# A change to a kernel

A Trainium2 kernel in raw Bass. Each change is traced through the code before it is run; then its result is given, and at the end why.

## The inputs

From the reference program:

~~~python
kernel_name = 'mk_cond_seq_d2_seqx_r8_9f6b7b'
~~~

The reference program's inputs, by name, type and shape:

~~~text
x: float32 [128, 32, 128]
cond_1024: float32 [128, 128]
L0_cond_Wqkv: float32 [128, 384]
L0_cond_bqkv: float32 [384]
L0_cond_Wproj: float32 [128, 128]
L0_cond_bproj: float32 [128]
L0_cond_W1: float32 [128, 512]
L0_cond_b1: float32 [512]
L0_cond_W2: float32 [512, 128]
L0_cond_b2: float32 [128]
L0_cond_Wt: float32 [128, 768]
L0_cond_bt: float32 [768]
L0_cond_g1: float32 [128]
L0_cond_be1: float32 [128]
L0_cond_g2: float32 [128]
L0_cond_be2: float32 [128]
L1_cond_norm1_w: float32 [128]
L1_cond_film1_w: float32 [128, 256]
L1_cond_film1_b: float32 [256]
L1_cond_q_w: float32 [128, 128]
L1_cond_q_b: float32 [128]
L1_cond_k_w: float32 [128, 128]
L1_cond_k_b: float32 [128]
L1_cond_v_w: float32 [128, 128]
L1_cond_v_b: float32 [128]
L1_cond_proj_w: float32 [128, 128]
L1_cond_proj_b: float32 [128]
L1_cond_norm2_w: float32 [128]
L1_cond_film2_w: float32 [128, 256]
L1_cond_film2_b: float32 [256]
L1_cond_mlp_w1: float32 [128, 512]
L1_cond_mlp_b1: float32 [512]
L1_cond_mlp_w2: float32 [512, 128]
L1_cond_mlp_b2: float32 [128]
~~~

## The kernel

This version passes the check below. Parts that the changes do not touch are left out, as marked.

~~~python
from contextlib import ExitStack
import concourse.bass as bass
from concourse import mybir
F32 = mybir.dt.float32
ALU = mybir.AluOpType
ACT = mybir.ActivationFunctionType
AX_X = mybir.AxisListType.X
P = 128
D = 128
NB = 128
L = 32
H, HD = 16, 8
FF = 512
NC = FF // P
TB = P // L
NT = NB * L // P
TG = 4
NG = NT // TG
GB = TG * TB
GN = TG * P
HQ = 4
VW = HD + 1
OW = H * VW
SCALE0 = HD ** -0.5
# ... lines 25 to 28 left out
W_AT, W_ALL = {}, 0
for _name, _n in W_NAMES:
    W_AT[_name] = (W_ALL, _n)
# ... lines 32 to 34 left out
C_AT, C_ALL = {}, 0
# ... lines 36 to 38 left out
R_NAMES = ["gate0", "gate1", "bproj0", "b2_0", "bproj1", "b2_1"]
def build(nc, x, cond, weights, columns, rows, out):
    with ExitStack() as ctx:
        def sb(name, shape):
            return ctx.enter_context(nc.sbuf_tensor(name, shape, F32))
        def sem(name):
            return ctx.enter_context(nc.semaphore(name))
        gates_d = nc.dram_tensor("gates_scratch", [NB, 2 * D], F32, kind="Internal").ap()
        values_d = nc.dram_tensor("values_scratch", [2, GN, OW], F32, kind="Internal").ap()
        X = sb("X", [P, NT, D])
        gate = sb("gate", [P, NT, 2 * D])
# ... lines 50 to 56 stand in the diff
        gate_b = sb("gate_b", [NB, 2 * D])
        vT, wvp, bcol = sb("vT", [D, D]), sb("wvp", [D, D]), sb("bcol", [D, 2, D])
        q_bias, k_bias, r_sums, r_mask = sb("q_bias", [D, 1]), sb("k_bias", [D, HQ]), sb("r_sums", [D, H]), sb("r_mask", [D, HQ])
        ident, mask, minus_half = (
            sb("ident", [P, P]), sb("mask", [P, P]), sb("minus_half", [P, TG]))
# ... lines 62 to 66 left out
        hA, h = sb("hA", [P, 2, GN]), sb("h", [P, 2, GN])
        Qs = sb("Qs", [P, 2, GN])
        Vs = sb("Vs", [P, 2, TG * OW])
        Qx = sb("Qx", [P, 2, GB, HQ, L])
# ... lines 71 to 92 stand in the diff
        xhat_ready, hT_ready, hA_ready, h_ready = (
            sem(n) for n in ("xhat_ready", "hT_ready", "hA_ready", "h_ready"))
        gb_ready, xg_ready, y_ready, y_used, x_updated = (
            sem(n) for n in ("gb_ready", "xg_ready", "y_ready", "y_used", "x_updated"))
        qkv_ready, qkv_moved, kx_ready = sem("qkv_ready"), sem("qkv_moved"), sem("kx_ready")
# ... lines 98 to 105 stand in the diff
                             "p1T_moved", "rden1_ready"))
        u_ready, g_ready = sem("u_ready"), sem("g_ready")
        out_done = sem("out_done")
        def w(name, i=0, n=D):
            at = W_AT[name][0] + i * n
            return W[:, at:at + n]
        def c(name, i=0):
            at = C_AT[name][0] + i
            return col[:, at:at + 1]
        def r(name):
            return row[:, R_NAMES.index(name), :]
        def by_tile(ap):
            return ap.rearrange("p (t d) -> p t d", t=TG)
        def by_seq(ap):
            return ap.rearrange("p (b t) -> p b t", t=L)
# ... lines 121 to 133 stand in the diff
                return slice(g * TG, (g + 1) * TG)
            return bass.ds(((gg) % NG) * TG, TG)
        def x_tile(gg, t):
            if isinstance(gg, int):
# ... lines 138 to 146 left out
        @block.sync
        def _(sp):
# ... lines 149 to 183 stand in the diff
            sp.wait_ge(out_done, 16 * NG)
        @block.gpsimd
        def _(pool):
# ... lines 187 to 191 left out
            def power(gg, p):
                pool.wait_ge(v_ready, gg + 1)
                wait(pool, xhat_ready, gg - 1)
                pool.tensor_tensor(rstd[:, p, :], v_sb[:, p, :], minus_half[:, :], ALU.pow).then_inc(pool_chain, 1)
                pool.wait_ge(pool_chain, gg + 2)
                pool.tensor_tensor(shift[:, p, :], mk[:, p, :], rstd[:, p, :], ALU.mult).then_inc(rstd_ready, 1)
            def add_shift(gg, p, phase=0, g=-1):
                pool.wait_ge(hA_ready, gg + 1)
                if phase == 0:
                    wait(pool, qkv_ready, 3 * (g + 1))
                elif phase == 2:
                    pool.wait_ge(qkv1_ready, 3 * (g + 1))
                else:
# ... lines 205 to 255 stand in the diff
            def link(ins):
                links[0] += 1
                ins.then_inc(dve_pre, 1)
                dve.wait_ge(dve_pre, links[0])
# ... lines 260 to 265 left out
            dve.memset(Vs[:, :, :], 1.0)
            link(dve.memset(mask[:, :], OFF_BLOCK))
# ... lines 268 to 277 stand in the diff
                last.then_inc(mv_done, 1)
                dve.wait_ge(mv_done, gg + 1)
                wait(dve, rstd_ready, gg - 1)
# ... lines 281 to 286 left out
            def modulate(gg, p, stats_of=None):
                if stats_of is not None:
                    dve.wait_ge(stats_done, stats_of + 1)
                dve.wait_ge(hT_ready, gg + 1)
                wait(dve, h_ready, gg - 1)
                dve.tensor_tensor(by_seq(hA[:, p, :]), by_seq(hT_ps[:, :]),
                                  A[:, seqs(gg)].unsqueeze(2).broadcast_to([P, GB, L]), ALU.mult).then_inc(hA_ready, 1)
            def update(phase, g, p):
# ... lines 295 to 300 left out
                if phase < 2:
                    dve.wait_ge(x_updated, gg + 1)
                    dve.tensor_tensor(by_tile(yG[:, :]), by_tile(y_ps[:, :]), gate[:, x_group(g), D * phase:D * (phase + 1)],
                                      ALU.mult).then_inc(y_used, 1)
                elif phase == 2:
                    dve.wait_ge(xg_ready, gg + 1)
# ... lines 307 to 339 stand in the diff
                dve.tensor_tensor(by_tile(Ss[:, p, :]), by_tile(bank[7][:, :]),
                                  mask[:, :].unsqueeze(1).broadcast_to([P, TG, P]), ALU.add).then_inc(s1_masked, 1)
                dve.wait_ge(s1_masked, g + 1)
                dve.tensor_reduce(max1[:, :], by_tile(Ss[:, p, :]), AX_X, ALU.max).then_inc(max1_ready, 1)
                dve.wait_ge(max1_ready, g + 1)
                dve.tensor_scalar(nmax1[:, p, :], max1[:, :], -SCALE1, None, ALU.mult).then_inc(sm1_ready, 1)
            def first_stats(gg):
                dve.wait_ge(x_in[gg], 16)
# ... lines 348 to 425 stand in the diff
                        aggregate(gg + 3, 1 - p)
                    elif g < 6:
                        modulate(gg + 2, p)
                    if isinstance(g, int) and g == 0:
                        update(phase - 1, 7, 1)
                    else:
# ... lines 432 to 460 stand in the diff
                for t in range(TG):
                    last = act.activation(xhat[:, p, P * t:P * (t + 1)], X[:, x_tile(gg, t), :], ACT.Identity,
                                          bias=shift[:, p, t:t + 1], scale=rstd[:, p, t:t + 1])
                last.then_inc(xhat_ready, 1)
            def move_q(g, p, k):
                act.wait_ge(qkv_ready, 3 * g + 1)
                wait(act, q_spread[p], 16 * HQ * k)
                act.activation(Qs[:, p, :], bank[2][:, :], ACT.Identity, bias=q_bias[:, :], scale=SCALE0).then_inc(qkv_moved, 1)
# ... lines 469 to 475 left out
            def move_v(g, p, k):
                act.wait_ge(qkv_ready, 3 * g + 3)
                wait(act, v_stored[p], 16 * k)
                vs = Vs[:, p, :].rearrange("p (n w) -> p n w", w=VW)
                act.activation(vs[:, :, 0:HD], bank[2][:, :].rearrange("p (n d) -> p n d", d=HD),
                               ACT.Copy).then_inc(qkv_moved, 1)
            def exps(g, t):
                tile = 4 * g + t
# ... lines 484 to 489 stand in the diff
            def gelus(m, p):
                for n in range(NC):
                    act.wait_ge(u_ready, NC * m + n + 1)
                    bias = c("b1_0" if m_layer[0] == 0 else "b1_1", n)
                    act.activation(gT[:, p, n, :], bank[2 + n][:, :], ACT.Gelu, bias=bias).then_inc(g_ready, 1)
# ... lines 495 to 525 stand in the diff
                    m = (phase // 2) * NG + g
                    if isinstance(g, int) and g == 0 and phase == 3:
# ... lines 528 to 547 left out
            def move_qkv1(g, p, which):
# ... lines 549 to 553 left out
                else:
                    act.activation(Vs[:, p, 0:GN], bank[4][:, :], ACT.Copy).then_inc(qkv1_moved, 1)
            def attention1(g, p):
                first = isinstance(g, int) and g == 0
# ... lines 558 to 596 stand in the diff
                wait(pe, qkv_moved, 2 * g)
                pe.matmul(bank[2][:, :], w("Wqkv", 0), h[:, p, :], start=True, stop=True).then_inc(qkv_ready, 1)
# ... lines 599 to 601 left out
            def values0(g, p):
                pe.wait_ge(qkv_moved, 2 * g + 1)
                for t in range(TG):
                    last = pe.matmul(bank[2][:, P * t:P * (t + 1)], h[:, p, P * t:P * (t + 1)], w("Wqkv", 2),
                                     start=True, stop=True)
# ... lines 607 to 613 stand in the diff
                                     start=True, stop=True)
                last.then_inc(s_ready, 1)
# ... lines 616 to 633 left out
            def project0(g, p):
                pe.wait_ge(ot_moved, g + 1)
                for t in range(TG):
                    last = pe.matmul(y_ps[:, P * t:P * (t + 1)], OTs[:, p, P * t:P * (t + 1)], w("Wproj"),
# ... lines 638 to 645 stand in the diff
            pe.matmul(bank[5][:, 3 * D:4 * D], bcol[:, 1, :], w("proj1"), start=True, stop=True).then_inc(fold_ready, 1)
            pe.wait_ge(q_spread[0], 16 * HQ)
            pe.wait_ge(kx_ready, HQ)
# ... lines 649 to 686 stand in the diff
                for n in range(NC):
                    wait(pe, g_ready, NC * (m - 1) + n + 1)
# ... lines 689 to 702 left out
            def qkv1(g, p):
# ... lines 704 to 707 left out
                for t in range(TG):
                    last = pe.matmul(bank[4][:, P * t:P * (t + 1)], h[:, p, P * t:P * (t + 1)], wvp[:, :],
# ... lines 710 to 716 stand in the diff
                last.then_inc(s1_ready, 1)
# ... lines 718 to 722 left out
            def values1(g, p):
                pe.wait_ge(p1T_moved, g + 1)
                pe.wait_ge(x_updated, 2 * NG + g + 1)
                for t in range(TG):
                    at = slice(P * t, P * (t + 1))
                    last = pe.matmul(y_ps[:, at], PT[:, p, at], Vs[:, p, at], start=True, stop=True)
                last.then_inc(y_ready, 1)
            def mlp(phase):
                def step(g, p):
# ... lines 732 to 738 stand in the diff
                    if first and phase == 3:
                        probs_T(7, 1)
                    if phase < 3 or not isinstance(g, int) or g < 6:
# ... lines 742 to 744 left out
                    elif phase == 1:
                        project0(7, 1)
                    else:
# ... lines 748 to 769 stand in the diff
           L1_cond_norm1_w, L1_cond_film1_w, L1_cond_film1_b, L1_cond_q_w, L1_cond_q_b, L1_cond_k_w, L1_cond_k_b,
# ... lines 771 to 781 left out
    bt = np.asarray(L0_cond_bt).reshape(6, D)
# ... lines 783 to 805 left out
~~~

## The check

Each version is built for the chip and then run in the instruction-level simulator with its race detector on. The run must end, and the outputs must be finite and agree with the reference within bounds. A version can fail by a data race, a semaphore race, a deadlock, NaN or inf, wrong values, a read of memory that it has not written, or a refusal by the build. The simulator fills memory that was never written with NaN and refuses most reads of bytes that still belong to an earlier tile.

## Change 1, to the kernel above

~~~diff
--- before.py
+++ after.py
@@ -50,7 +50,7 @@
         W = sb("W", [P, W_ALL])
         col = sb("col", [P, C_ALL])
         row = sb("row", [P, len(R_NAMES), D])
-        c_tok, e_tok, s_tok = sb("c_tok", [NB, D]), sb("e_tok", [NB, D]), sb("s_tok", [NB, D])
+        c_tok, eT, warm = sb("c_tok", [NB, D]), sb("eT", [D, NB]), sb("warm", [P, 1])
         cT, sT = sb("cT", [D, NB]), sb("sT", [D, NB])
         A, B = sb("A", [D, 4 * NB]), sb("B", [D, 4 * NB])
         t_mul, one_plus = sb("t_mul", [D, NB]), sb("one_plus", [D, 8])
@@ -71,22 +71,24 @@
         Kx = sb("Kx", [P, 2, HQ, GN])
         Vx = sb("Vx", [P, 2, GB, HQ, HQ * VW])
         smax = sb("smax", [P, 2, TB * HQ])
+        Sc = sb("Sc", [P, GN])
         Ss, St = sb("Ss", [P, 2, GN]), sb("St", [P, 2, GN])
         PT = sb("PT", [P, TG, GN])
         rden, On, OTs = sb("rden", [P, 2 * H]), sb("On", [P, 2, GN]), sb("OTs", [P, 2, GN])
-        xg, yG, gb = sb("xg", [P, GN]), sb("yG", [P, GN]), sb("gb", [P, GN])
+        xg, yG, gb = sb("xg", [P, 2, GN]), sb("yG", [P, GN]), sb("gb", [P, GN])
         max1, nmax1 = sb("max1", [P, TG]), sb("nmax1", [P, 2, TG])
         den1, rden1 = sb("den1", [P, 2, TG]), sb("rden1", [P, TG])
         gT = Qx[:, :, :, :, :].rearrange("p v (n b) a t -> p v n (b a t)", n=NC)
         bank = [ctx.enter_context(nc.psum_tensor(f"bank{i}", [P, 512], F32)) for i in range(8)]
         hT_ps, y_ps = bank[0], bank[1]
         x_in = [sem(f"x_in{i}") for i in range(5)]
-        cond_in, col_in, wt_in, wrest_in, wmlp_in = (sem(n) for n in ("cond_in", "col_in", "wt_in", "wrest_in", "wmlp_in"))
+        cond_in, col_in, row_in, wt_in, wrest_in, wmlp_in = (sem(n) for n in ("cond_in", "col_in", "row_in", "wt_in", "wrest_in", "wmlp_in"))
         consts_ready, zeros_ready = sem("consts_ready"), sem("zeros_ready")
-        exp_c, silu_ready, dve_pre = sem("exp_c"), sem("silu_ready"), sem("dve_pre")
+        exp_c, dve_pre, bias_ready = sem("exp_c"), sem("dve_pre"), sem("bias_ready")
         condT_ready = sem("condT_ready")
         film_ready, gate_ready, ab_ready = sem("film_ready"), sem("gate_ready"), sem("ab_ready")
-        gates_stored, gates_in = sem("gates_stored"), sem("gates_in")
+        gates_stored = sem("gates_stored")
+        gates_in = [sem(f"gates_in{i}") for i in range(2)]
         fold_ready, fold_copied, rows_ready = sem("fold_ready"), sem("fold_copied"), sem("rows_ready")
         stats_done, mv_done, v_ready, rstd_ready = sem("stats_done"), sem("mv_done"), sem("v_ready"), sem("rstd_ready")
         pool_chain, dve_chain = sem("pool_chain"), sem("dve_chain")
@@ -98,8 +100,10 @@
         q_spread = [sem(f"q_spread{i}") for i in range(2)]
         v_stored = [sem(f"v_stored{i}") for i in range(2)]
         v_spread = [sem(f"v_spread{i}") for i in range(2)]
-        s_ready, smax_ready, s_used, st_ready, pt_ready, pv_done = (
-            sem(n) for n in ("s_ready", "smax_ready", "s_used", "st_ready", "pt_ready", "pv_done"))
+        s_copied = sem("s_copied")
+        s_ready, smax_ready, st_ready, pt_ready, pv_done = (
+            sem(n) for n in ("s_ready", "smax_ready", "st_ready", "pt_ready", "pv_done"))
+        s_used = [sem(f"s_used{i}") for i in range(2)]
         rden_ready, o_used, ot_ready, ot_moved = (sem(n) for n in ("rden_ready", "o_used", "ot_ready", "ot_moved"))
         qkv1_ready, qkv1_moved, s1_ready, s1_masked, max1_ready, sm1_ready, p1_ready, p1T_ready, p1T_moved, rden1_ready = (
             sem(n) for n in ("qkv1_ready", "qkv1_moved", "s1_ready", "s1_masked", "max1_ready", "sm1_ready", "p1_ready", "p1T_ready",
@@ -121,13 +125,16 @@
         def wait(eng, s, n):
             if not isinstance(n, int) or n > 0:
                 eng.wait_ge(s, n)
-        def group_steps(eng, step, last_loop=6):
-            step(0, 0)
-            with eng.Fori(0, last_loop // 2) as i:
-                step(i * 2 + 1, 1)
-                step(i * 2 + 2, 0)
-            for g in range(last_loop + 1, NG):
+        def group_steps(eng, step, first=1, turns=3):
+            for g in range(first):
                 step(g, g % 2)
+            with eng.Fori(0, turns) as i:
+                step(i * 2 + first, first % 2)
+                step(i * 2 + first + 1, (first + 1) % 2)
+            for g in range(first + 2 * turns, NG):
+                step(g, g % 2)
+        def known(g, low, high):
+            return not isinstance(g, int) or low <= g < high
         def x_group(gg):
             if isinstance(gg, int):
                 g = gg % NG
@@ -149,35 +156,51 @@
             xv = x.rearrange("(i p) d -> p i d", p=P)
             ov = out.rearrange("(i p) d -> p i d", p=P)
             sp.dma_start(c_tok[:, :], cond).then_inc(cond_in, 16)
-            for g in range(4):
+            sp.dma_start(X[:, 0:TG, :], xv[:, 0:TG, :]).then_inc(x_in[0], 16)
+            lo, hi = W_AT["Wt"][0], W_AT["Wproj"][0]
+            sp.dma_start(W[:, lo:hi], weights[:, lo:hi]).then_inc(wt_in, 16)
+            for g in range(1, 4):
                 sp.dma_start(X[:, TG * g:TG * (g + 1), :], xv[:, TG * g:TG * (g + 1), :]).then_inc(x_in[g], 16)
             sp.dma_start(X[:, 4 * TG:, :], xv[:, 4 * TG:, :]).then_inc(x_in[4], 16)
-            sp.wait_ge(gate_ready, 1)
-            sp.dma_start(gates_d, gate_b[:, :]).then_inc(gates_stored, 16)
-            sp.wait_ge(gates_stored, 16)
-            src = gates_d.rearrange("(i b) d -> b i d", b=TB)
-            for b in range(TB):
-                sp.dma_start(gate[L * b:L * (b + 1), :, :],
-                             src[b:b + 1, :, :].broadcast_to([L, NT, 2 * D])).then_inc(gates_in, 16)
-            sp.wait_ge(zeros_ready, 1)
-            def spread(g, p, k):
-                wait(sp, s_ready, 4 * g - 3)
+            def spread_q(g, p):
+                wait(sp, s_ready, 4 * g - 4)
                 sp.wait_ge(qkv_moved, 2 * g + 1)
                 for a in range(HQ):
                     sp.dma_start(Qx[L * a:L * (a + 1), p, :, a, :], by_seq(Qs[L * a:L * (a + 1), p, :])).then_inc(q_spread[p], 16)
+            def spread_v(g, p, k):
                 sp.wait_ge(qkv_moved, 2 * g + 2)
-                wait(sp, pv_done, 4 * g - 3)
+                wait(sp, pv_done, 4 * g - 4)
                 sp.dma_start(values_d[p].rearrange("(t x) w -> x t w", x=P),
                              Vs[:, p, :].rearrange("p (t w) -> p t w", t=TG)).then_inc(v_stored[p], 16)
                 sp.wait_ge(v_stored[p], 16 * (k + 1))
                 src = values_d[p].rearrange("(b l) (a w) -> a l b w", l=L, a=HQ)
                 for a in range(HQ):
                     sp.dma_start(Vx[L * a:L * (a + 1), p, :, a, :], src[a]).then_inc(v_spread[p], 16)
-            spread(0, 0, 0)
-            with sp.Fori(0, 3) as i:
-                spread(i * 2 + 1, 1, i)
-                spread(i * 2 + 2, 0, i + 1)
-            spread(7, 1, 3)
+            sp.wait_ge(zeros_ready, 1)
+            spread_q(0, 0)
+            sp.wait_ge(gate_ready, 1)
+            sp.dma_start(gates_d, gate_b[:, :]).then_inc(gates_stored, 16)
+            sp.wait_ge(zeros_ready, 2)
+            spread_v(0, 0, 0)
+            spread_q(1, 1)
+            sp.wait_ge(gates_stored, 16)
+            src = gates_d.rearrange("(i b) d -> b i d", b=TB)
+            def spread_gates(i):
+                for b in range(TB):
+                    sp.dma_start(gate[L * b:L * (b + 1), :, D * i:D * (i + 1)],
+                                 src[b:b + 1, :, D * i:D * (i + 1)].broadcast_to([L, NT, D])).then_inc(gates_in[i], 16)
+            spread_gates(0)
+            spread_v(1, 1, 0)
+            spread_q(2, 0)
+            spread_gates(1)
+            with sp.Fori(0, 2) as i:
+                spread_v(i * 2 + 2, 0, i + 1)
+                spread_q(i * 2 + 3, 1)
+                spread_v(i * 2 + 3, 1, i + 1)
+                spread_q(i * 2 + 4, 0)
+            spread_v(6, 0, 3)
+            spread_q(7, 1)
+            spread_v(7, 1, 3)
             for g in range(NG):
                 sp.wait_ge(x_updated, 3 * NG + 2 + g)
                 sp.dma_start(ov[:, x_group(g), :], X[:, x_group(g), :]).then_inc(out_done, 16)
@@ -205,51 +228,82 @@
                     pool.wait_ge(u_ready, NC * ((phase // 2) * NG + g + 1))
                 pool.tensor_tensor(by_seq(h[:, p, :]), by_seq(hA[:, p, :]),
                                    B[:, seqs(gg)].unsqueeze(2).broadcast_to([P, GB, L]), ALU.add).then_inc(h_ready, 1)
-            def keep(phase, g):
+            def subtract_max(g, t):
+                tile = 4 * g + t
+                pool.wait_ge(s_copied, 2 * g + t // 2 + 1)
+                pool.wait_ge(smax_ready, tile + 1)
+                pool.tensor_tensor(by_seq(Ss[:, 1, :]), by_seq(Sc[:, :]),
+                                   smax[:, 1, :].unsqueeze(2).broadcast_to([P, TB * HQ, L]),
+                                   ALU.subtract).then_inc(s_used[1], 1)
+            def keep(phase, g, p):
                 gg = phase * NG + g
                 bias = r(["bproj0", "b2_0", "bproj1", "b2_1"][phase]).unsqueeze(1).broadcast_to([P, TG, D])
-                pool.wait_ge(x_updated, gg + 1)
+                wait(pool, x_updated, gg)
                 if phase < 2:
                     pool.tensor_tensor(by_tile(gb[:, :]), gate[:, x_group(g), D * phase:D * (phase + 1)], bias,
                                        ALU.mult).then_inc(gb_ready, 1)
                     pool.wait_ge(gb_ready, gg + 1)
-                    pool.tensor_tensor(by_tile(xg[:, :]), by_tile(gb[:, :]), X[:, x_group(g), :],
+                    pool.tensor_tensor(by_tile(xg[:, p, :]), by_tile(gb[:, :]), X[:, x_group(g), :],
                                        ALU.add).then_inc(xg_ready, 1)
                 else:
-                    pool.tensor_tensor(by_tile(xg[:, :]), X[:, x_group(g), :], bias, ALU.add).then_inc(xg_ready, 1)
-            def add_gated(phase, g):
+                    pool.tensor_tensor(by_tile(xg[:, p, :]), X[:, x_group(g), :], bias, ALU.add).then_inc(xg_ready, 1)
+            def add_gated(phase, g, p):
                 gg = phase * NG + g
                 pool.wait_ge(y_used, gg + 2)
                 at = x_group(g) if isinstance(g, int) else bass.ds((gg + NG) % NG * TG, TG)
-                pool.tensor_tensor(X[:, at, :], by_tile(yG[:, :]), by_tile(xg[:, :]), ALU.add).then_inc(x_updated, 1)
+                pool.tensor_tensor(X[:, at, :], by_tile(yG[:, :]), by_tile(xg[:, p, :]), ALU.add).then_inc(x_updated, 1)
+            pool.memset(Qx[:, :, :, :, :], 0.0).then_inc(zeros_ready, 1)
             power(0, 0)
+            pool.memset(Vx[:, 0, :, :, :], 0.0)
             power(1, 1)
-            power(2, 0)
-            pool.memset(Qx[:, :, :, :, :], 0.0)
-            pool.memset(Vx[:, :, :, :, :], 0.0).then_inc(zeros_ready, 1)
-            pool.memset(yG[:, :], 0.0).then_inc(x_updated, 1)
             pool.wait_ge(ab_ready, 1)
             add_shift(0, 0)
+            pool.memset(Vx[:, 1, :, :, :], 0.0).then_inc(zeros_ready, 1)
             add_shift(1, 1)
-            for phase in range(4):
-                def step(g, p, phase=phase):
+            power(2, 0)
+            pool.memset(yG[:, :], 0.0).then_inc(x_updated, 1)
+            subtract_max(0, 1)
+            def attention0(g, p):
+                add_shift(g + 2, p, 0, g)
+                if known(g, 1, NG):
+                    keep(0, g, p)
+                subtract_max(g, 3)
+                power(g + 3, 1 - p)
+                if known(g, 0, 1) and isinstance(g, int):
+                    for i in range(5):
+                        pool.wait_ge(x_in[i], 16)
+                    pool.wait_ge(gates_in[0], 16 * TB)
+                    pool.wait_ge(rows_ready, 1)
+                    keep(0, g, p)
+                else:
+                    add_gated(0, g - 1, 1 - p)
+                if known(g, 0, NG - 1):
+                    subtract_max(g + 1, 1)
+            def attention1(g, p):
+                power(2 * NG + g + 3, 1 - p)
+                if isinstance(g, int) and g == 0:
+                    add_gated(1, 7, 1)
+                keep(2, g, p)
+                add_shift(2 * NG + g + 2, p, 2, g)
+            def mlp(phase):
+                def step(g, p):
                     gg = phase * NG + g
-                    g_first = isinstance(g, int) and g == 0
-                    if phase < 3 or not isinstance(g, int) or g < 6:
+                    first = isinstance(g, int) and g == 0
+                    if phase == 1 or known(g, 0, 6):
                         add_shift(gg + 2, p, phase, g)
-                    if phase < 3 or not isinstance(g, int) or g < 5:
+                    if phase == 1 or known(g, 0, 5):
                         power(gg + 3, 1 - p)
-                    if phase == 0 and isinstance(g, int) and g == 0:
-                        for i in range(5):
-                            pool.wait_ge(x_in[i], 16)
-                        pool.wait_ge(gates_in, 16 * TB)
-                        pool.wait_ge(rows_ready, 1)
-                    if g_first and phase in (1, 2):
-                        add_gated(phase - 1, 7)
-                    elif phase < 2 and not g_first:
-                        add_gated(phase, g - 1)
-                    keep(phase, g)
-                group_steps(pool, step, 6 if phase < 3 else 4)
+                    if phase == 1 and first:
+                        pool.wait_ge(gates_in[1], 16 * TB)
+                        add_gated(0, 7, 1)
+                    elif phase == 1:
+                        add_gated(1, g - 1, 1 - p)
+                    keep(phase, g, p)
+                return step
+            group_steps(pool, attention0)
+            group_steps(pool, mlp(1))
+            group_steps(pool, attention1)
+            group_steps(pool, mlp(3), turns=2)
         @block.vector
         def _(dve):
             links = [0]
@@ -268,10 +322,14 @@
             for b in range(TB):
                 last = dve.memset(mask[L * b:L * (b + 1), L * b:L * (b + 1)], 0.0)
             link(last)
-            def row_stats(gg):
-                for t in range(TG):
+            dve.wait_ge(consts_ready, 1)
+            link(dve.tensor_reduce(r_sums[:, :], ident[:, :].rearrange("p (n d) -> p n d", d=HD), AX_X, ALU.add))
+            link(dve.tensor_reduce(r_mask[:, :], r_sums[:, :].rearrange("p (a r) -> p r a", a=HQ), AX_X, ALU.add))
+            def row_stats(gg, tiles=range(TG)):
+                for t in tiles:
                     last = dve.bn_stats(stats[:, t, :], X[:, x_tile(gg, t), :])
-                last.then_inc(stats_done, 1)
+                if tiles[-1] == TG - 1:
+                    last.then_inc(stats_done, 1)
             def aggregate(gg, p):
                 for t in range(TG):
                     last = dve.bn_aggr(mv[:, t, :], stats[:, t, :])
@@ -307,33 +365,35 @@
                     for t in range(TG):
                         last = dve.scalar_tensor_tensor(
                             out=X[:, x_tile(g, t), :], in0=y_ps[:, P * t:P * (t + 1)], scalar=rden1[:, t:t + 1],
-                            in1=xg[:, P * t:P * (t + 1)], op0=ALU.mult, op1=ALU.add)
+                            in1=xg[:, p, P * t:P * (t + 1)], op0=ALU.mult, op1=ALU.add)
                     last.then_inc(x_updated, 1)
                 else:
                     dve.wait_ge(xg_ready, gg + 1)
-                    dve.tensor_tensor(X[:, x_group(g), :], by_tile(y_ps[:, :]), by_tile(xg[:, :]),
+                    dve.tensor_tensor(X[:, x_group(g), :], by_tile(y_ps[:, :]), by_tile(xg[:, p, :]),
                                       ALU.add).then_inc(x_updated, 1)
-            def scores_max(g, t):
-                tile, q = 4 * g + t, t % 2
-                S = bank[4 + q][:, :].rearrange("p (n k) -> p n k", k=L)
-                dve.wait_ge(s_ready, tile + 1)
-                dve.tensor_reduce(smax[:, q, :], S, AX_X, ALU.max).then_inc(smax_ready, 1)
-                dve.wait_ge(smax_ready, tile + 1)
-                dve.tensor_tensor(Ss[:, q, :].rearrange("p (n k) -> p n k", k=L), S,
-                                  smax[:, q, :].unsqueeze(2).broadcast_to([P, TB * HQ, L]),
-                                  ALU.subtract).then_inc(s_used, 1)
-                dve.wait_ge(s_used, tile + 1)
-                wait(dve, pt_ready, tile - 1)
-                dve.transpose(St[:, q, :], Ss[:, q, :]).then_inc(st_ready, 1)
+            def row_max(g, t):
+                dve.wait_ge(s_ready, 4 * g + t + 1)
+                dve.tensor_reduce(smax[:, t % 2, :], by_seq(bank[4 + t % 2][:, :]), AX_X, ALU.max).then_inc(smax_ready, 1)
+            def subtract_max(g, t):
+                dve.wait_ge(smax_ready, 4 * g + t + 1)
+                dve.tensor_tensor(by_seq(Ss[:, 0, :]), by_seq(bank[4][:, :]),
+                                  smax[:, 0, :].unsqueeze(2).broadcast_to([P, TB * HQ, L]),
+                                  ALU.subtract).then_inc(s_used[0], 1)
+            def turn(g, t):
+                dve.wait_ge(s_used[t % 2], 2 * g + t // 2 + 1)
+                wait(dve, pt_ready, 4 * g + t - 1)
+                dve.transpose(St[:, t % 2, :], Ss[:, t % 2, :]).then_inc(st_ready, 1)
+            def o_bank(half):
+                return bank[6 + half][:, 0:2 * OW].rearrange("p (n w) -> p n w", w=VW)
+            def invert_sums(g, half):
+                dve.wait_ge(pv_done, 4 * g + 2 * half + 2)
+                dve.reciprocal(rden[:, :].unsqueeze(2), o_bank(half)[:, :, HD:VW]).then_inc(rden_ready, 1)
             def normalise(g, p, half):
-                O = bank[6 + half][:, 0:2 * OW].rearrange("p (n w) -> p n w", w=VW)
-                dve.wait_ge(pv_done, 4 * g + 2 * half + 2)
-                dve.reciprocal(rden[:, :].unsqueeze(2), O[:, :, HD:VW]).then_inc(rden_ready, 1)
                 dve.wait_ge(rden_ready, 2 * g + half + 1)
                 if half == 0:
-                    wait(dve, ot_ready, g)
+                    wait(dve, ot_ready, g - 1)
                 dve.tensor_tensor(On[:, p, 2 * P * half:2 * P * (half + 1)].rearrange("p (n d) -> p n d", d=HD),
-                                  O[:, :, 0:HD], rden[:, :].unsqueeze(2).broadcast_to([P, 2 * H, HD]),
+                                  o_bank(half)[:, :, 0:HD], rden[:, :].unsqueeze(2).broadcast_to([P, 2 * H, HD]),
                                   ALU.mult).then_inc(o_used, 1)
             def softmax1(g, p):
                 dve.wait_ge(s1_ready, g + 1)
@@ -348,78 +408,100 @@
                 row_stats(gg)
                 dve.wait_ge(stats_done, gg + 1)
                 aggregate(gg, gg % 2)
+            dve.wait_ge(condT_ready, 1)
+            link(dve.tensor_copy(cT[:, :], bank[1][:, 0:NB]))
             first_stats(0)
             dve.wait_ge(exp_c, 1)
-            link(dve.tensor_scalar(s_tok[:, :], e_tok[:, :], 1.0, None, ALU.add))
-            link(dve.reciprocal(e_tok[:, :], s_tok[:, :]))
-            dve.tensor_tensor(s_tok[:, :], c_tok[:, :], e_tok[:, :], ALU.mult).then_inc(silu_ready, 1)
-            first_stats(1)
-            dve.wait_ge(condT_ready, 1)
-            dve.tensor_copy(cT[:, :], bank[1][:, 0:NB])
-            dve.tensor_copy(sT[:, :], bank[1][:, NB:2 * NB]).then_inc(y_used, 1)
-            dve.wait_ge(col_in, 32)
+            link(dve.tensor_scalar(sT[:, :], eT[:, :], 1.0, None, ALU.add))
+            link(dve.reciprocal(eT[:, :], sT[:, :]))
+            dve.tensor_tensor(sT[:, :], cT[:, :], eT[:, :], ALU.mult).then_inc(y_used, 1)
+            dve.wait_ge(col_in, 16)
             for n, (name, i) in enumerate((("bt", 1), ("bt", 4), ("f1b", 0), ("f2b", 0))):
                 dve.tensor_scalar(one_plus[:, n:n + 1], c(name, i), 1.0, None, ALU.add)
-            dve.tensor_scalar(q_bias[:, :], c("bq"), SCALE0, None, ALU.mult)
-            dve.tensor_copy(bcol[:, 0, :], c("bv").broadcast_to([D, D]))
-            link(dve.tensor_copy(bcol[:, 1, :], c("v1b").broadcast_to([D, D])))
-            dve.wait_ge(consts_ready, 1)
-            link(dve.tensor_reduce(r_sums[:, :], ident[:, :].rearrange("p (n d) -> p n d", d=HD), AX_X, ALU.add))
-            link(dve.tensor_reduce(r_mask[:, :], r_sums[:, :].rearrange("p (a r) -> p r a", a=HQ), AX_X, ALU.add))
-            link(dve.tensor_scalar(k_bias[:, :], r_mask[:, :], c("bk"), None, ALU.mult))
-            first_stats(2)
-            dve.wait_ge(film_ready, 1)
-            for phase, (g_, be, sh) in enumerate((("g1", "be1", 0), ("g2", "be2", 3))):
+            link(dve.tensor_scalar(q_bias[:, :], c("bq"), SCALE0, None, ALU.mult))
+            first_stats(1)
+            def film0(phase, g_, be, sh):
+                dve.wait_ge(film_ready, phase + 1)
                 at = slice(phase * NB, (phase + 1) * NB)
-                scale_ps = bank[2][:, (2 * phase + 1) * NB:(2 * phase + 2) * NB]
-                shift_ps = bank[2][:, 2 * phase * NB:(2 * phase + 1) * NB]
+                scale_ps = bank[2 + phase][:, NB:2 * NB]
+                shift_ps = bank[2 + phase][:, 0:NB]
+                link(dve.tensor_scalar(t_mul[:, :], scale_ps, one_plus[:, phase:phase + 1], c(be), ALU.add, ALU.mult))
                 dve.tensor_scalar(A[:, at], scale_ps, one_plus[:, phase:phase + 1], c(g_), ALU.add, ALU.mult)
-                link(dve.tensor_scalar(t_mul[:, :], scale_ps, one_plus[:, phase:phase + 1], c(be), ALU.add, ALU.mult))
-                link(dve.scalar_tensor_tensor(out=B[:, at], in0=shift_ps, scalar=c("bt", sh), in1=t_mul[:, :],
-                                              op0=ALU.add, op1=ALU.add))
+                dve.scalar_tensor_tensor(out=B[:, at], in0=shift_ps, scalar=c("bt", sh), in1=t_mul[:, :],
+                                         op0=ALU.add, op1=ALU.add).then_inc(ab_ready, 1)
+            film0(0, "g1", "be1", 0)
+            dve.tensor_scalar(k_bias[:, :], r_mask[:, :], c("bk"), None, ALU.mult).then_inc(bias_ready, 1)
+            dve.wait_ge(ab_ready, 1)
+            modulate(0, 0)
+            modulate(1, 1)
+            dve.wait_ge(row_in, 16)
+            dve.wait_ge(film_ready, 2)
+            dve.tensor_tensor(gate_b[:, 0:D], bank[4][:, 0:D], r("gate0"), ALU.add)
+            dve.tensor_tensor(gate_b[:, D:2 * D], bank[4][:, D:2 * D], r("gate1"), ALU.add).then_inc(gate_ready, 1)
+            film0(1, "g2", "be2", 3)
             for phase, (n_, f) in ((2, ("n1", "f1b")), (3, ("n2", "f2b"))):
                 at = slice(phase * NB, (phase + 1) * NB)
-                scale_ps = bank[3][:, (2 * phase - 4) * NB:(2 * phase - 3) * NB]
-                shift_ps = bank[3][:, (2 * phase - 3) * NB:(2 * phase - 2) * NB]
+                scale_ps = bank[4 + phase][:, 0:NB]
+                shift_ps = bank[4 + phase][:, NB:2 * NB]
                 dve.tensor_scalar(A[:, at], scale_ps, one_plus[:, phase:phase + 1], c(n_), ALU.add, ALU.mult)
                 last = dve.tensor_scalar(B[:, at], shift_ps, c(f, 1), None, ALU.add)
-            link(last)
-            dve.sem_inc(ab_ready, 1)
-            modulate(0, 0)
-            dve.tensor_tensor(gate_b[:, 0:D], bank[4][:, 0:D], r("gate0"), ALU.add)
-            dve.tensor_tensor(gate_b[:, D:2 * D], bank[4][:, D:2 * D], r("gate1"), ALU.add).then_inc(gate_ready, 1)
-            modulate(1, 1)
+            last.then_inc(ab_ready, 1)
+            first_stats(2)
+            dve.tensor_copy(bcol[:, 0, :], c("bv").broadcast_to([D, D]))
+            dve.tensor_copy(bcol[:, 1, :], c("v1b").broadcast_to([D, D]))
             dve.wait_ge(fold_ready, 1)
             dve.tensor_copy(vT[:, :], bank[5][:, 0:D]).then_inc(fold_copied, 1)
             dve.wait_ge(fold_ready, 2)
             dve.tensor_copy(wvp[:, :], bank[5][:, D:2 * D])
             dve.tensor_tensor(r("bproj0"), bank[5][:, 2 * D:3 * D], r("bproj0"), ALU.add)
             dve.tensor_tensor(r("bproj1"), bank[5][:, 3 * D:4 * D], r("bproj1"), ALU.add).then_inc(rows_ready, 1)
+            row_max(0, 0)
+            subtract_max(0, 0)
+            turn(0, 0)
+            row_max(0, 1)
             dve.wait_ge(x_in[3], 16)
             dve.wait_ge(x_in[4], 16)
             def attention0(g, p):
-                scores_max(g, 0)
-                if not (isinstance(g, int) and g == 0):
+                first = isinstance(g, int) and g == 0
+                turn(g, 1)
+                modulate(g + 2, p)
+                if not first:
+                    invert_sums(g - 1, 1)
+                row_max(g, 2)
+                if not first:
                     normalise(g - 1, 1 - p, 1)
-                scores_max(g, 1)
-                row_stats(g + 3)
-                modulate(g + 2, p, g + 3)
+                subtract_max(g, 2)
+                row_stats(g + 3, (0, 1))
+                turn(g, 2)
+                row_stats(g + 3, (2, 3))
+                row_max(g, 3)
+                dve.wait_ge(stats_done, g + 4)
                 aggregate(g + 3, 1 - p)
-                scores_max(g, 2)
+                invert_sums(g, 0)
+                turn(g, 3)
+                if known(g, 0, NG - 1):
+                    row_max(g + 1, 0)
                 normalise(g, p, 0)
-                scores_max(g, 3)
-                if not (isinstance(g, int) and g == 0):
+                if known(g, 0, NG - 1):
+                    subtract_max(g + 1, 0)
+                if not first:
                     update(0, g - 1, 1 - p)
-                if isinstance(g, int) and g == 0:
-                    dve.wait_ge(gates_in, 16 * TB)
+                if known(g, 0, NG - 1):
+                    turn(g + 1, 0)
+                    row_max(g + 1, 1)
+                if first:
+                    dve.wait_ge(gates_in[0], 16 * TB)
             def mlp(phase):
                 def step(g, p):
                     gg = phase * NG + g
                     if isinstance(g, int) and g == 0:
                         if phase == 1:
+                            dve.wait_ge(gates_in[1], 16 * TB)
+                            invert_sums(7, 1)
                             normalise(7, 1, 1)
                         else:
                             softmax1(7, 1)
+                            update(2, 6, 0)
                     if phase < 3 or not isinstance(g, int) or g < 5:
                         row_stats(gg + 3)
                         modulate(gg + 2, p, gg + 3)
@@ -432,29 +514,31 @@
                         update(phase, g - 1, 1 - p)
                 return step
             def attention1(g, p):
-                if not (isinstance(g, int) and g == 0):
+                if known(g, 1, NG):
                     softmax1(g - 1, 1 - p)
                 row_stats(2 * NG + g + 3)
-                modulate(2 * NG + g + 2, p, 2 * NG + g + 3)
+                dve.wait_ge(stats_done, 2 * NG + g + 4)
                 aggregate(2 * NG + g + 3, 1 - p)
                 if isinstance(g, int) and g == 0:
                     update(1, 7, 1)
-                else:
-                    update(2, g - 1, 1 - p)
+                if known(g, 2, NG):
+                    update(2, g - 2, p)
+                modulate(2 * NG + g + 2, p)
             group_steps(dve, attention0)
             group_steps(dve, mlp(1))
-            group_steps(dve, attention1)
-            group_steps(dve, mlp(3), 4)
+            group_steps(dve, attention1, first=2)
+            group_steps(dve, mlp(3), turns=2)
             update(3, 7, 1)
         @block.scalar
         def _(act):
             act.dma_start(col[:, :], columns).then_inc(col_in, 16)
-            act.dma_start(row[:, :, :], rows.unsqueeze(0).broadcast_to([P, len(R_NAMES), D])).then_inc(col_in, 16)
-            cut = [0, W_AT["Wproj"][0], W_AT["W1_0"][0], W_ALL]
-            for s_in, lo, hi in zip((wt_in, wrest_in, wmlp_in), cut, cut[1:]):
-                act.dma_start(W[:, lo:hi], weights[:, lo:hi]).then_inc(s_in, 16)
-            act.wait_ge(cond_in, 16)
-            act.activation(e_tok[:, :], c_tok[:, :], ACT.Exp, scale=-1.0).then_inc(exp_c, 1)
+            lo, hi = W_AT["Wproj"][0], W_AT["W1_0"][0]
+            act.dma_start(W[:, lo:hi], weights[:, lo:hi]).then_inc(wrest_in, 16)
+            act.wait_ge(consts_ready, 1)
+            act.activation(warm[:, :], minus_half[:, 0:1], ACT.Exp)
+            act.wait_ge(condT_ready, 1)
+            act.activation(eT[:, :], bank[1][:, 0:NB], ACT.Exp, scale=-1.0).then_inc(exp_c, 1)
+            act.dma_start(row[:, :, :], rows.unsqueeze(0).broadcast_to([P, len(R_NAMES), D])).then_inc(row_in, 16)
             def apply(gg, p):
                 act.wait_ge(rstd_ready, gg + 1)
                 wait(act, hT_ready, gg - 1)
@@ -484,6 +568,10 @@
                 act.wait_ge(st_ready, tile + 1)
                 wait(act, pv_done, tile - 3)
                 act.activation(PT[:, t, :], St[:, t % 2, :], ACT.Exp).then_inc(pt_ready, 1)
+            def copy_scores(g, t):
+                act.wait_ge(s_ready, 4 * g + t + 1)
+                wait(act, s_used[1], 2 * g + t // 2)
+                act.activation(Sc[:, :], bank[5][:, :], ACT.Copy).then_inc(s_copied, 1)
             def move_o(g, p):
                 act.wait_ge(ot_ready, g + 1)
                 act.activation(OTs[:, p, :], bank[1][:, :], ACT.Copy).then_inc(ot_moved, 1)
@@ -495,31 +583,40 @@
             m_layer = [0]
             apply(0, 0)
             apply(1, 1)
-            apply(2, 0)
-            act.wait_ge(ab_ready, 1)
+            act.wait_ge(bias_ready, 1)
+            act.dma_start(W[:, hi:], weights[:, hi:]).then_inc(wmlp_in, 16)
             move_q(0, 0, 0)
             move_k(0, 0)
             move_v(0, 0, 0)
-            def attention0(g, p, k=0):
-                more = not (isinstance(g, int) and g == NG - 1)
-                if more:
-                    move_q(g + 1, 1 - p, k)
-                exps(g, 0)
-                if more:
+            apply(2, 0)
+            move_q(1, 1, 0)
+            exps(0, 0)
+            copy_scores(0, 1)
+            def attention0(g, p, k):
+                first = isinstance(g, int) and g == 0
+                exps(g, 1)
+                if known(g, 0, NG - 1):
                     move_k(g + 1, 1 - p)
-                exps(g, 1)
-                if more:
-                    move_v(g + 1, 1 - p, k)
-                if not (isinstance(g, int) and g == 0):
+                copy_scores(g, 3)
+                exps(g, 2)
+                if known(g, 0, NG - 1):
+                    move_v(g + 1, 1 - p, k if p == 0 else k + 1)
+                if not first:
                     move_o(g - 1, 1 - p)
-                exps(g, 2)
                 exps(g, 3)
                 apply(g + 3, 1 - p)
+                if known(g, 0, NG - 1):
+                    exps(g + 1, 0)
+                if known(g, 0, NG - 2):
+                    move_q(g + 2, p, k + 1)
+                if known(g, 0, NG - 1):
+                    copy_scores(g + 1, 1)
             attention0(0, 0, 0)
-            with act.Fori(0, 3) as i:
-                attention0(i * 2 + 1, 1, i + 1)
+            with act.Fori(0, 2) as i:
+                attention0(i * 2 + 1, 1, i)
                 attention0(i * 2 + 2, 0, i + 1)
-            attention0(7, 1)
+            for g in range(5, NG):
+                attention0(g, g % 2, g // 2)
             def mlp(phase):
                 def step(g, p):
                     m_layer[0] = phase // 2
@@ -558,39 +655,41 @@
                 if not first:
                     exps1(g - 1, 1 - p)
                 move_qkv1(g, p, 0)
+                move_qkv1(g, p, 1)
+                move_qkv1(g, p, 2)
                 if not first:
                     move_p1(g - 1, 1 - p)
-                move_qkv1(g, p, 1)
-                move_qkv1(g, p, 2)
                 apply(2 * NG + g + 3, 1 - p)
             group_steps(act, mlp(1))
             group_steps(act, attention1)
-            group_steps(act, mlp(3), 4)
+            group_steps(act, mlp(3), turns=2)
         @block.tensor
         def _(pe):
             pe.wait_ge(consts_ready, 1)
-            pe.wait_ge(silu_ready, 1)
-            pe.transpose(bank[1][:, 0:NB], c_tok[:, :], ident[:, :])
-            pe.transpose(bank[1][:, NB:2 * NB], s_tok[:, :], ident[:, :]).then_inc(condT_ready, 1)
+            pe.wait_ge(cond_in, 16)
+            pe.transpose(bank[1][:, 0:NB], c_tok[:, :], ident[:, :]).then_inc(condT_ready, 1)
             def rows_T(gg, p):
                 pe.wait_ge(xhat_ready, gg + 1)
                 wait(pe, hA_ready, gg)
                 for t in range(TG):
                     last = pe.transpose(hT_ps[:, P * t:P * (t + 1)], xhat[:, p, P * t:P * (t + 1)], ident[:, :])
                 last.then_inc(hT_ready, 1)
-            rows_T(0, 0)
             pe.wait_ge(y_used, 1)
             pe.wait_ge(wt_in, 16)
-            for n, i in enumerate((0, 1, 3, 4)):
-                pe.matmul(bank[2][:, n * NB:(n + 1) * NB], w("Wt", i), sT[:, :], start=True, stop=True)
-            for n, name in enumerate(("film1", "film2")):
-                for i in range(2):
-                    pe.matmul(bank[3][:, (2 * n + i) * NB:(2 * n + i + 1) * NB], w(name, i), cT[:, :], start=True, stop=True)
+            for n, i in enumerate((0, 1)):
+                last = pe.matmul(bank[2][:, n * NB:(n + 1) * NB], w("Wt", i), sT[:, :], start=True, stop=True)
+            last.then_inc(film_ready, 1)
+            rows_T(0, 0)
+            for n, i in enumerate((3, 4)):
+                pe.matmul(bank[3][:, n * NB:(n + 1) * NB], w("Wt", i), sT[:, :], start=True, stop=True)
             for n, i in enumerate((2, 5)):
                 last = pe.matmul(bank[4][:, n * D:(n + 1) * D], sT[:, :], w("Wt", i), start=True, stop=True)
+            for m, name in enumerate(("film1", "film2")):
+                for n in range(2):
+                    last = pe.matmul(bank[6 + m][:, n * NB:(n + 1) * NB], w(name, n), cT[:, :], start=True, stop=True)
             last.then_inc(film_ready, 1)
+            rows_T(1, 1)
             pe.wait_ge(wrest_in, 16)
-            rows_T(1, 1)
             pe.transpose(bank[5][:, 0:D], w("v1"), ident[:, :]).then_inc(fold_ready, 1)
             def queries0(g, p):
                 pe.wait_ge(h_ready, g + 1)
@@ -607,7 +706,11 @@
                 last.then_inc(qkv_ready, 1)
             def scores0(g, p, t):
                 tile = 4 * g + t
-                wait(pe, s_used, tile - 1)
+                if t % 2 == 0:
+                    wait(pe, s_used[0], 2 * g + t // 2)
+                else:
+                    wait(pe, smax_ready, tile - 1)
+                    wait(pe, s_copied, 2 * g + t // 2)
                 for b in range(TB):
                     at = P * t + L * b
                     last = pe.matmul(bank[4 + t % 2][:, P * b:P * (b + 1)], Qx[:, p, TB * t + b, :, :].rearrange("p a t -> p (a t)"), Kx[:, p, :, at:at + L],
@@ -638,8 +741,10 @@
                                      start=True, stop=True)
                 last.then_inc(y_ready, 1)
             queries0(0, 0)
+            pe.wait_ge(ab_ready, 2)
             keys0(0, 0)
             values0(0, 0)
+            queries0(1, 1)
             pe.wait_ge(fold_copied, 1)
             pe.matmul(bank[5][:, D:2 * D], vT[:, :], w("proj1"), start=True, stop=True)
             pe.matmul(bank[5][:, 2 * D:3 * D], bcol[:, 0, :], w("Wproj"), start=True, stop=True)
@@ -649,38 +754,38 @@
             scores0(0, 0, 0)
             pe.wait_ge(rows_ready, 1)
             scores0(0, 0, 1)
-            def attention0(g, p, k=None):
+            def attention0(g, p, k):
                 first = isinstance(g, int) and g == 0
-                more = not (isinstance(g, int) and g == NG - 1)
-                if more:
-                    queries0(g + 1, 1 - p)
+                rows_T(g + 2, p)
                 scores0(g, p, 2)
-                if more:
+                if known(g, 0, NG - 1):
                     keys0(g + 1, 1 - p)
-                pe.wait_ge(v_spread[p], 16 * HQ * (k if p else k + 1))
+                pe.wait_ge(v_spread[p], 16 * HQ * (k + 1))
                 weigh0(g, p, 0)
                 scores0(g, p, 3)
-                if more:
+                if known(g, 0, NG - 1):
                     values0(g + 1, 1 - p)
                 if not first:
                     output_T(g - 1, 1 - p)
-                rows_T(g + 2, p)
                 weigh0(g, p, 1)
-                if more:
-                    pe.wait_ge(q_spread[1 - p], 16 * HQ * (k + 1))
+                if known(g, 0, NG - 1):
+                    pe.wait_ge(q_spread[1 - p], 16 * HQ * ((k if p == 0 else k + 1) + 1))
                     pe.wait_ge(kx_ready, HQ * (g + 2))
                     scores0(g + 1, 1 - p, 0)
                 if not first:
                     project0(g - 1, 1 - p)
+                if known(g, 0, NG - 2):
+                    queries0(g + 2, p)
                 weigh0(g, p, 2)
-                if more:
+                if known(g, 0, NG - 1):
                     scores0(g + 1, 1 - p, 1)
                 weigh0(g, p, 3)
             attention0(0, 0, 0)
-            with pe.Fori(0, 3) as i:
-                attention0(i * 2 + 1, 1, i + 1)
+            with pe.Fori(0, 2) as i:
+                attention0(i * 2 + 1, 1, i)
                 attention0(i * 2 + 2, 0, i + 1)
-            attention0(7, 1, 4)
+            for g in range(5, NG):
+                attention0(g, g % 2, g // 2)
             def up(phase, g, p):
                 m = (phase // 2) * NG + g
                 pe.wait_ge(h_ready, phase * NG + g + 1)
@@ -710,7 +815,8 @@
                                      start=True, stop=True)
                 last.then_inc(qkv1_ready, 1)
             def scores1(g, p):
-                pe.wait_ge(qkv1_moved, 3 * g + 3)
+                pe.wait_ge(qkv1_moved, 3 * g + 2)
+                wait(pe, s1_masked, g)
                 for t in range(TG):
                     at = slice(P * t, P * (t + 1))
                     last = pe.matmul(bank[7][:, at], Qs[:, p, at], Kx[:, p, 0, at], start=True, stop=True)
@@ -732,7 +838,7 @@
                     gg = phase * NG + g
                     first = isinstance(g, int) and g == 0
                     if first and phase == 3:
-                        scores1(7, 1)
+                        values1(6, 0)
                     up(phase, g, p)
                     if first and phase == 1:
                         output_T(7, 1)
@@ -748,22 +854,21 @@
                         values1(7, 1)
                 return step
             def attention1(g, p):
-                first = isinstance(g, int) and g == 0
-                if first:
-                    rows_T(2 * NG + g + 2, p)
+                if isinstance(g, int) and g == 0:
                     down(1, 7, 1)
-                    qkv1(0, 0)
-                else:
-                    scores1(g - 1, 1 - p)
-                    qkv1(g, p)
+                if known(g, 2, NG):
+                    values1(g - 2, p)
+                qkv1(g, p)
+                rows_T(2 * NG + g + 2, p)
+                if known(g, 1, NG):
                     probs_T(g - 1, 1 - p)
-                    rows_T(2 * NG + g + 2, p)
-                    values1(g - 1, 1 - p)
-            pe.wait_ge(s_used, 4 * NG)
+                scores1(g, p)
+            pe.wait_ge(s_copied, 2 * NG)
+            pe.wait_ge(smax_ready, TG * NG)
             pe.wait_ge(wmlp_in, 16)
             group_steps(pe, mlp(1))
-            group_steps(pe, attention1)
-            group_steps(pe, mlp(3), 4)
+            group_steps(pe, attention1, first=2)
+            group_steps(pe, mlp(3), turns=2)
             down(3, 7, 1)
 def kernel(x, cond_1024, L0_cond_Wqkv, L0_cond_bqkv, L0_cond_Wproj, L0_cond_bproj, L0_cond_W1, L0_cond_b1,
            L0_cond_W2, L0_cond_b2, L0_cond_Wt, L0_cond_bt, L0_cond_g1, L0_cond_be1, L0_cond_g2, L0_cond_be2,
~~~

### Trace

1. Hunks in order.
   - Tokens: `e_tok`, `s_tok` become `eT`, `warm`. `Sc` is new, and `xg` gains a slot axis.
   - Semaphores: `row_in`, `bias_ready`, `s_copied`, and lists `gates_in[2]`, `s_used[2]`. `group_steps` takes `first`, `turns`; `known` is new.
   - SP: the Wt load moves here; the spreads are split into `spread_q`, `spread_v`, `spread_gates`.
   - Pool: `subtract_max` for odd tiles, earlier `keep`, new prologue and steps.
   - DVE: `row_max`, `subtract_max`, `turn`, `invert_sums`, `normalise`; film results now in banks 2, 3, 4, 6, 7; new attention orders.
   - ACT: Exp from bank 1, `copy_scores` from bank 5 to `Sc`, moves reordered.
   - PE: film split, scores waits, rotated attention0 and attention1.

2. Loop cover. `first=1, turns=3` gives 0, 1..6, 7. `first=2` gives 0, 1, 2..7. `turns=2` gives 0, 1..4, 5..7. SP issues q0, v0, q1, v1, q2, then v2,q3,v3,q4 / v4,q5,v5,q6, then v6,q7,v7. Every group occurs once with parity g%2.

3. Prologue film. Does any matmul overwrite a bank still being read? Bank 2: `queries0(0,0)` needs `h_ready` 1, which follows `ab_ready` 1, incremented after film0(0) read bank 2. Bank 3: `pe.wait_ge(ab_ready, 2)` follows film0(1). Bank 4's gate reads stand before film0(1) in DVE order. Banks 6 and 7 are read before `turn(0,0)`, and the first weighing needs PT, which needs that turn.

4. New names. `eT` is written by the Exp and read after `exp_c`. `cT` and `sT` precede `y_used` 1, on which PE waits. `k_bias` carries `bias_ready`, and ACT waits on it before the moves; it also covers the column load transitively. `row` is guarded by `row_in` on DVE and by `rows_ready` on Pool. `warm` reads `minus_half` after `consts_ready`; who writes `minus_half` is in left-out lines, so that stays open. Likewise `weights` below `W_AT["Wt"][0]` load only if Wt is not first; the name table is left out.

5. Can moving `qkv_moved` break its meaning? ACT order is q0, v0, q1, v1, q2, v2, q3: q(g) is count 2g+1 and v(g) is 2g+2. SP waits exactly on those, and PE's `queries0` waits 2g. `move_q(g+2,p,k+1)` with k=g//2 waits for (g+2)//2 earlier spreads. `move_v(g+1)` uses k for even g, k+1 for odd, which is (g+1)//2. At g=1: 1, the store of group 0. PE's `q_spread` wait for g+1 is 64·((g+1)//2+1). All agree, and no later DMA set on one semaphore starts before the earlier set has been waited out through PE or ACT.

6. Qx and Vx reuse: `spread_q(g)` waits `s_ready` 4g-4, all scores of g-2. `spread_v(g)` waits `pv_done` 4g-4, all weighings of g-2, which themselves had waited on `v_spread`, so `values_d` is free too. `zeros_ready` 1 covers Qx, 2 covers both Vx slots.

7. Odd tiles. `row_max(g,3)` overwrites `smax[:,1]`, which Pool reads for tile 1. DVE's `turn(g,1)` has waited `s_used[1]` ≥ 2g+1 earlier in its queue. For `row_max(g+1,1)`, `turn(g,3)` waited 2g+2. Pool overwriting `Ss[:,1]` waits `smax_ready` for a `row_max` that stands after the previous odd turn on DVE's strict FIFO. `Sc` is rewritten only after `s_used[1]` 2g+t//2.

8. Bank 4 and bank 5 against PE: even tiles wait `s_used[0]` 2g+t//2; odd ones wait `smax_ready` tile-1 and `s_copied` 2g+t//2. At g=0,t=3 these are 2 and 1, the reads of tile 1. Before the MLP, PE waits `s_copied` 16 and `smax_ready` 32; the last bank-4 subtract precedes `row_max(7,3)`.

9. Is the bank-5 pair itself ordered? `row_max(g,1)` on DVE and `copy_scores(g,1)` on ACT both wait `s_ready` 4g+2, neither waits for the other, and both read bank 5. The same holds for bank 1 after `condT_ready`: the `cT` copy and the Exp. The Trainium skill's PSUM page states that ScalarE-read with VectorE-read on one bank and quadrant also collides on silicon. Neither read changes bytes, so it is no ordinary data race. Whether this check counts a pair of reads is not shown. It remains the open risk.

10. Attention0 as a wait graph, step g. PE: rows_T(g+2), scores 2, keys, weigh 0, scores 3, values, output_T(g-1), weigh 1, scores(g+1,0), project0(g-1), queries0(g+2), weigh 2, scores(g+1,1), weigh 3. ACT's `exps(g+1,0)` needs DVE's `turn(g+1,0)`, which stands after `update(0,g-1)`, which needs project0, which needs `move_o(g-1)`, earlier on ACT. `move_q(g+2)` needs queries0, which needs h(g+2) from Pool's first instruction of step g, and that needs `modulate(g+2)` early in DVE's step. Pool's `add_gated(0,g-1)` needs that update; its `subtract_max(g+1,1)` needs `row_max(g+1,1)`, after it on DVE. At g=7 the guards drop the g+1 items. No cycle is found.

11. `keep` now waits `x_updated` ≥ gg. Phase 0: count is 1 after the yG memset and g+2 after add_gated(g), so keep(g) starts after add_gated(g-2), the last user of `xg[p]`. Phase 2: update(2,g) yields 18+g; keep(2,g) waits 16+g, update(2,g-2). Phase 3: keep(3,1) waits 25, update(2,7). The slot is free each time. Stores wait 26+g, matching update(3,g).

12. Phase 2 lag. `values1(g-2)` at PE step g waits `x_updated` 15+g, which is update(2,g-3), and `p1T_moved` g-1 from ACT step g-1. `scores1(g)` waits `qkv1_moved` 3g+2, the q and k moves, and `s1_masked` g for bank 7. `Vs` is safe: `move_p1(g)` follows `move_qkv1(g+1,2)`, and values1(g) precedes qkv1(g+2). `den1[p]` is read by update(2,g-2) before softmax1(g) on DVE releases exps1(g). Phase 3 step 0 has values1(6), then update(2,6), then values1(7) waiting 24.

13. `rden`: invert(g-1,1), normalise(g-1,1), invert(g,0), normalise(g,0) in DVE order, counts 2g, 2g+1. `On[p]` waits `ot_ready` g-1, output_T(g-2), the previous user. Gate halves wait `gates_in[0]` and `[1]` at 64 on both Pool and DVE.

14. Operand rules: Pool reads only SBUF in `subtract_max`, since `Sc` is the copy; the gate additions have one PSUM input. SBUF grows by about 4 KiB, small.

15. Weighing: slots, counts and wait order agree throughout. The riskiest new access is bank 5 read by ACT and DVE together; its PE writer is closed by `wait(pe, smax_ready, tile - 1)` with `wait(pe, s_copied, ...)`, but the two reads stay unordered. The forecast is a pass, with a PSUM bank conflict as the main alternative.

Verdict before the run: it passes the check (chance of passing: 73 in 100).

### Result

The version failed with a data race.

~~~text
PsumBankConflict: PSUM bank conflict (core 0): DVE READ(bank1) and the earlier Activation READ(bank1) both use PSUM bank 1, partitions 0-31, and nothing orders them: the earlier instruction is Activation instruction #4 and engine DVE is only synchronized with Activation instructions through #0.
Prior Instruction I-2144 : ACT Activation wait:S[condT_ready]>=1 out=[dt.float32@eT_set:[[128, 128], [1, 128]]] in=[dt.float32@bank1_set:[[512, 128], [1, 128]], 0, -1, 0] func=ActivationFunctionType.Exp  update:S[exp_c]++1
Current Instruction I-826 : DVE TensorCopy wait:S[condT_ready]>=1 out=[dt.float32@cT_set:[[128, 128], [1, 128]]] in=[dt.float32@bank1_set:[[512, 128], [1, 128]]]  update:S[dve_pre]++1
~~~

## Trying a fix

Step 9 found this fault. The message's DVE TensorCopy I-826 into `cT` and Activation I-2144, the Exp into `eT`, both wait only `condT_ready` and read bank 1. The repair must order them, and also step 9's bank-5 pair, `row_max` at odd `t` with `copy_scores`.

~~~diff
--- before.py
+++ after.py
@@ -374,4 +374,6 @@
             def row_max(g, t):
                 dve.wait_ge(s_ready, 4 * g + t + 1)
+                if t % 2 == 1:
+                    dve.wait_ge(s_copied, 2 * g + t // 2 + 1)
                 dve.tensor_reduce(smax[:, t % 2, :], by_seq(bank[4 + t % 2][:, :]), AX_X, ALU.max).then_inc(smax_ready, 1)
             def subtract_max(g, t):
@@ -409,8 +411,8 @@
                 dve.wait_ge(stats_done, gg + 1)
                 aggregate(gg, gg % 2)
+            first_stats(0)
             dve.wait_ge(condT_ready, 1)
+            dve.wait_ge(exp_c, 1)
             link(dve.tensor_copy(cT[:, :], bank[1][:, 0:NB]))
-            first_stats(0)
-            dve.wait_ge(exp_c, 1)
             link(dve.tensor_scalar(sT[:, :], eT[:, :], 1.0, None, ALU.add))
             link(dve.reciprocal(eT[:, :], sT[:, :]))
~~~

`exp_c` puts the `cT` copy after the Exp, and `s_copied` at 2g+t//2+1 puts each odd `row_max` after its own copy. The new risk is a cycle between DVE and ACT: `copy_scores(g, 3)` needs only `turn(g, 1)` and older work, and `copy_scores(g + 1, 1)` needs `turn(g + 1, 0)`, both earlier on DVE. No space is added. A hidden fault in the rotated phases, whose waits are partly left out, is the main doubt. Chance of passing: 80 in 100.

The patched version failed with a data race.

~~~text
RaceCondition: Single-core race (core 0)
WRITE(rden) without proper synchronization with prior op READ(rden) which is DVE instruction #289, but this WRITE is only synchronized with DVE instructions through #288.
Prior Instruction I-1331 : DVE TensorTensor wait:S[ot_ready]>=6 out=[dt.float32@On_set+512:[[1024, 128], [1, 256]]] in=[dt.float32@bank6_set:[[512, 128], [9, 32], [1, 8]], dt.float32@rden_set:[[32, 128], [1, 32], [0, 8]]] op=AluOpType.mult  update:S[o_used]++1
Current Instruction I-1337 : DVE Reciprocal wait:S[pv_done]>=32 out=[dt.float32@rden_set:[[32, 128], [1, 32]]] in=[dt.float32@bank7_set+8:[[512, 128], [9, 32]]]  update:S[rden_ready]++1
~~~

### A second try, on top of the first

The bank-1 message is gone, so the first try's cause held; this fault lay behind it. I-1331 is `normalise(7, 1, 0)`, reading `rden`. I-1337 is `invert_sums(7, 1)`, whose `pv_done` value is 4·7+2+2 = 32; it overwrites `rden`. Both run on DVE, but the wait leaves DVE synchronized only through #288, one short of the read, #289. The change split `invert_sums` from `normalise`; for group 7 the `known` guards drop the `turn` and maximum work between them. DVE order in step 13 is thus not enough. `normalise(g, p, half)` brings `o_used` to 2g+half+1, so every `invert_sums` has to wait for 2g+half. The change also shortened `scores1`'s wait to 3g+2, which used to stand before the next `qkv1`; bank 4's reader likely needs 3g there.

~~~diff
--- before.py
+++ after.py
@@ -390,4 +390,5 @@
             def invert_sums(g, half):
                 dve.wait_ge(pv_done, 4 * g + 2 * half + 2)
+                wait(dve, o_used, 2 * g + half)
                 dve.reciprocal(rden[:, :].unsqueeze(2), o_bank(half)[:, :, HD:VW]).then_inc(rden_ready, 1)
             def normalise(g, p, half):
@@ -861,4 +862,5 @@
                 if known(g, 2, NG):
                     values1(g - 2, p)
+                wait(pe, qkv1_moved, 3 * g)
                 qkv1(g, p)
                 rows_T(2 * NG + g + 2, p)
~~~

For group 7 and half 1 the new wait is `o_used` at 15, the increment carried by #289 itself, so the overwrite follows the read. That increment is always earlier on DVE, so no cycle arises. The `qkv1_moved` wait asks only for the previous group's moves, which do not depend on the new `qkv1`. The doubt is another same-engine hazard in the rotated phases 1 to 3, which this run had not finished. Chance of passing: 77 in 100.

The patched version passed the check.

The runs confirm that both bank pairs and the `rden` overwrite are now ordered; the patched version was not run on a chip. It cures these faults and gives up the overlap of the paired reads. "every `invert_sums` has to wait" is too strong: other waits covered groups 0 to 6. No run here shows that a chip would lose the `rden` read: VectorE's queue is strict FIFO and the instruction of `update(0, 6, 0)` stands between the two accesses, so the `o_used` wait may do no more than satisfy the check. The `qkv1_moved` wait guesses at left-out lines and is unproven; from `g` = 2, `values1`'s `p1T_moved` wait already implies it.

## Why change 1 failed

Step 9 and the tries have the first fault right. The rule, from the Trainium skill's PSUM page, is that two engines on one bank and quadrant must not meet, reads against reads included. Before the change no such pair existed: the Exp took `c_tok` from SBUF, and DVE alone read the condition transposes and the score banks.

A chip would likely be harmed (not run): the page measured ScalarE-read with VectorE-read raising `PSUM_COLLISION`, with readers mostly getting wrong data.

The second fault has another rule: for this check, queue order on DVE does not order an overwrite after an earlier read. DVE must have waited, directly or through another engine's wait, for the reader's increment or for that of a later DVE compute instruction, or have executed an explicit drain. Before the change `scores_max(g, 3)`, with its own waits on `smax_ready` and `s_used`, stood between the two halves in every group, the last included. Afterwards only groups that have a successor kept such work there.

The trace in hindsight. Step 9 found the place: "The same holds for bank 1 after `condT_ready`: the `cT` copy and the Exp." It then discounted it with "Whether this check counts a pair of reads is not shown", and step 15 forecast a pass. The PSUM page that step 9 cited makes read against read a collision, so the two pairs should have decided the forecast. Step 15 ranked bank 5 as the risk, though bank 1 comes first in program order.

Step 4 checked `eT` and `cT` only for a writer before the reader, not for which engines share their source bank. Its sentence on `weights` below `W_AT["Wt"][0]` is false as well: none of the three loads covers those columns, so they are never loaded, which is harmless only if Wt comes first or nothing reads them. Step 3, on prologue film banks, asked only about overwriting. Step 8 checked PE against each reader, which says nothing of the readers between themselves.

Step 13 missed the second fault: it listed the `rden` accesses "in DVE order" and took that for enough, so step 15's "slots, counts and wait order agree throughout" is false too. Step 10 noted that "At g=7 the guards drop the g+1 items", but only to look for a cycle; it did not ask which waits went with them.

To carry over. When a change lets a second engine read a PSUM bank, look for a wait between the two readers, not just from each to the writer: ScalarE and VectorE reads of the same bank and quadrant, released by one semaphore count and ordered by nothing else, are a bank conflict. And when a guard drops work from the last group, recheck every buffer reuse on the same engine that the waits in that work used to cover.
